# A change to a kernel

A Trainium2 kernel in raw Bass. Each change is traced through the code before it is run; then its result is given, and at the end why.

## The inputs

From the reference program:

~~~python
kernel_name = 'mk_flamingo_gated_d1_seqx_r4_f0c29f'
~~~

The reference program's inputs, by name, type and shape:

~~~text
x: float32 [64, 128, 512]
ctx_2048: float32 [64, 128, 512]
g_xattn: float32 [1]
g_ffn: float32 [1]
L0_xattn_Wh: float32 [4, 128, 128]
L0_xattn_wg_w: float32 [512, 512]
L0_xattn_wo_w: float32 [512, 512]
L0_xattn_gn_gamma: float32 [512]
L0_xattn_gn_beta: float32 [512]
L0_ffn_gate_w: float32 [1408, 512]
L0_ffn_up_w: float32 [1408, 512]
L0_ffn_down_w: float32 [512, 1408]
L0_ffn_gate_s: float32 [1408]
L0_ffn_up_s: float32 [1408]
L0_ffn_down_s: float32 [512]
~~~

## The kernel

This version passes the check below. Parts that the changes do not touch are left out, as marked.

~~~python
import numpy as np
import concourse.bass as bass
from concourse import mybir
from contextlib import ExitStack
B, S, D, H, HD, NI = 64, 128, 512, 4, 128, 11
INTER = NI * 128
NG = B // 4
LATE = B - 4
NS = 8
NP = (NG - NS) // 2
SEMAPHORES = (
# ... lines 12 to 18 stand in the diff
    + ["p1", "p2", "p3", "p4", "p5", "p6", "p7", "p1c", "p5c", "sa", "sb", "oph", "hsh"]
    + ["sand", "opt", "opl", "oplp", "hsl", "u2", "c12", "c21", "c22", "ha", "hb"]
# ... lines 21 to 27 stand in the diff
        self.engine, self.s, self.seen = engine, s, {}
    def wait_ge(self, name, value):
        if self.seen.get(name, 0) < value:
            self.seen[name] = value
            self.engine.wait_ge(self.s[name], value)
def ctl(g, h):
    return 4 * g + h - 1
# ... lines 35 to 41 stand in the diff
    return len(PARTS) * m + n + 1
# ... lines 43 to 48 left out
def gated_layer(nc, x, ctx_t, wh, wh_t, wg, wo, gate_t, up_t, down_t, cols, rows, decay, eye, out):
    f32, f32r, u32, i32 = mybir.dt.float32, mybir.dt.float32r, mybir.dt.uint32, mybir.dt.int32
# ... lines 51 to 53 left out
    stack = ExitStack()
    with stack:
        def sb(name, shape, dt=f32):
            return stack.enter_context(nc.sbuf_tensor(name, shape, dt))
        def f(ap):
            return ap.bitcast(f32)
        at = {}
        def placed(name, shape, dt=f32):
            at[name] = -(-nc.sbuf_base // 32) * 32
            return sb(name, shape, dt)
        def over(name, base, kib, shape, dt=f32):
            return nc.alloc_sbuf_tensor_at(name, shape, dt, offset=at[base] + int(1024 * kib))
# ... lines 66 to 68 left out
        wgs = [xreg[:, 2048 * i:2048 * i + 2048].rearrange("p (k n) -> p k n", k=4) for i in range(2)]
# ... lines 70 to 74 left out
        tbuf = misc[:, 0:1024].rearrange("p (t n) -> p t n", t=2)
        wyt = [placed(f"wyt{i}", [128, 4, 256], f32r) for i in range(2)]
        turned = [placed(f"turned{i}", [128, 4, 256]) for i in range(2)]
        down = xreg[:, 0:NI * 512].rearrange("p (i n) -> p i n", i=NI)
        a_sb = [placed(f"a{i}", [128, 512], f32r) for i in range(2)]
        xbuf = placed("xbuf", [128, 2, 512])
# ... lines 81 to 86 left out
        xnt = [[part(16 * b + 8 * i, 512, k=4) for i in range(2)] for b in range(2)]
# ... lines 88 to 101 left out
        xr = placed("xr", [128, 8, 512])
# ... lines 103 to 110 stand in the diff
        mv = sb("mv", [128, 8, 2])
        rs = sb("rs", [128, 8])
        st2 = sb("st2", [128, 4, 6])
        mv2 = sb("mv2", [128, 8, 2])
# ... lines 115 to 126 stand in the diff
        fb = over("fb", "reg", 60, [128, 2, 4, 256])
        hall = over("hall", "reg", 0, [128, NI, 1024])
        hsp = [[over(f"hsp{b}{part}", "wyt0", 11 * b + 5.5 * part, [128, NI, 128], f32r) for part in range(2)] for b in range(2)]
        wbuf = [over(f"wbuf{i}", *place, [128, 2, 7, 128], f32r) for i, place in enumerate((("reg", 52), ("raw", 0), ("xr", 0)))]
        p1b = [over(f"p1b{i}", "xn", 2 * i, [128, 512]) for i in range(2)]
# ... lines 132 to 138 stand in the diff
        ptb = stack.enter_context(nc.psum_tensor("ptb", [128, 4, 128], f32))
# ... lines 140 to 146 stand in the diff
        wy_s = nc.dram_tensor("wy_scratch", [2, 128, D], f32, kind="Internal").ap()
        x2_s = nc.dram_tensor("x2_scratch", [B // 2, 2, 128, D], f32, kind="Internal").ap()
# ... lines 149 to 170 left out
        def down_bank(t):
            if t < 4 * NS:
                return banks[2 * ((15 * (t // 4) + 11 + t % 4) % 2)]
            return py(t)
# ... lines 175 to 178 left out
        def bank_y(t):
            return of_ps(0, 1) if t in (1, 3) else ptb[:, :, :]
# ... lines 181 to 184 left out
        def pw(t):
            return pyb[:, :] if t < LATE else banks[2 + t % 2]
# ... lines 187 to 192 left out
        def wyt_of(t):
# ... lines 194 to 199 stand in the diff
            return x2t[i][:, :, 256 * (q % 2):256 * (q % 2) + 256]
        s = {name: stack.enter_context(nc.semaphore(f"s_{name}")) for name in SEMAPHORES}
        block = stack.enter_context(nc.Block())
        @block.sync
        def _(e):
# ... lines 205 to 219 left out
            def v_store(t):
                p.wait_ge("vev", t + 1)
# ... lines 222 to 228 stand in the diff
                at = 1408 * (c - 8) + 704 * half
                e.dma_start(stg[:, :], down_flat[:, at:at + 704]).then_inc(s["lowld"], 16)
            def v_load(q):
                if q >= 4:
                    p.wait_ge("vlop", q - 3)
                elif q:
                    p.wait_ge("vlo", q)
                else:
                    p.wait_ge("ctlo", ctl(NG - 1, 3))
# ... lines 238 to 252 stand in the diff
                else:
                    p.wait_ge("xn", 2 * q + 58)
# ... lines 255 to 260 left out
            def residual(q):
# ... lines 262 to 264 left out
                else:
                    p.wait_ge("wolo", 4)
                    p.wait_ge("alo", 1)
                e.dma_start(xr[:, 4 + 2 * (q % 2):6 + 2 * (q % 2), :], x1_s[:, 2 * q:2 * q + 2, :]).then_inc(s[f"res{q % 2}"], 16)
# ... lines 269 to 279 stand in the diff
            def sums_store(u):
                k, half = divmod(u, 2)
# ... lines 282 to 288 stand in the diff
                    e.dma_start(ws_s[:, :, k, o, :].rearrange("j p n -> p j n"),
                                src[row + 128 * k:row + 128 * k + 128, :].rearrange("p (j n) -> p j n", n=128)).then_inc(s["gst"], 16)
            def weights_in(n):
                if n < 3:
                    p.wait_ge("sst", 64)
                    p.wait_ge("gst", 96)
# ... lines 295 to 301 stand in the diff
                    p.wait_ge("x1s1", 16 * (B // 4))
# ... lines 303 to 305 left out
            def pair_in(q):
                p.wait_ge("x2s", 16 * (q - 1))
                if q < 2 * NS + 4:
                    p.wait_ge("wo", B)
                else:
                    p.wait_ge("opl", 5 * ((q - 2 * NS) // 4))
                to = fb if q % 4 < 2 else fa
                blocks_in(x2_s[q], to[:, q % 2, :, :], "x2l")
            def blocks_in(scratch, dst, name):
                src = scratch.rearrange("t (u r) (c a j) -> a r c (t u) j", u=4, c=4, a=4)
# ... lines 316 to 326 stand in the diff
# ... lines 327 to 335 left out
            e.dma_start(xr[:, 7, :].rearrange("p (h n) -> p h n", h=4), wh.rearrange("h d e -> d h e")).then_inc(s["whr2"], 16)
            ct_load(0, 0)
            x_load(2)
# ... lines 339 to 345 stand in the diff
# ... lines 346 to 349 left out
                if g < 12:
                    if g >= 8:
                        p.wait_ge(f"scr{g % 2}", 16 * (g // 2))
                    src, dst, _ = chunks[g]
# ... lines 354 to 401 left out
# ... lines 402 to 411 stand in the diff
# ... lines 412 to 416 left out
            for g in range(NS):
                for step in range(15):
# ... lines 419 to 426 left out
# ... lines 427 to 451 stand in the diff
                            for q in range(4):
                                pair_in(2 * NS + q)
# ... lines 454 to 457 left out
            out_store(2 * NS - 1)
            for m in range(NP):
# ... lines 460 to 468 stand in the diff
                        residual(q)
                        residual(q + 1)
                    if n and j and n + 2 < NI * NP:
# ... lines 472 to 477 stand in the diff
# ... lines 478 to 487 left out
        def _(e):
# ... lines 489 to 515 left out
            def v_hi(q):
# ... lines 517 to 523 left out
                e.copy(vs_of(q)[0], raw[:, 0:2, :]).then_inc(s["vhi"])
            def wo_hi(k):
# ... lines 526 to 545 stand in the diff
                e.copy(x2_pair(q, 0), turned[1][:, :, :]).then_inc(s["tb2h"])
# ... lines 547 to 651 left out
            p.wait_ge("cols", 16)
# ... lines 653 to 663 stand in the diff
            x2_hi(1)
            w_out(LATE + 3)
# ... lines 666 to 676 stand in the diff
                    if step < 11:
                        silu(g, step)
# ... lines 679 to 686 stand in the diff
            for m in range(NP):
# ... lines 688 to 704 left out
        def _(e):
# ... lines 706 to 723 left out
                e.tensor_tensor(xt_to(t, 1), bank_x(t), f(xt_to(t, 0)), ALU.subtract).then_inc(s["tbxe"])
# ... lines 725 to 732 left out
                e.tensor_tensor(wgs[1][:, k, :], tmp[:, k, :], f(wgs[0][:, k, :]), ALU.subtract).then_inc(s["wglo"])
# ... lines 734 to 741 left out
            def low_bits(src, name):
                p.wait_ge("ones", 3)
                for other, count in checks.items():
                    p.wait_ge(other, count)
                width = src.shape[-1]
                e.scalar_tensor_tensor(lowacc[:, 0:width], src.bitcast(u32), 0xFFF, lowacc[:, 0:width],
                                       ALU.bitwise_and, ALU.bitwise_or).then_inc(s[name])
                checks[name] += 1
            def low_weights(c, half):
# ... lines 751 to 753 left out
                else:
                    p.wait_ge("lowld", 16 * (2 * c + half - 15))
                    low_bits(stg[:, :], "and")
# ... lines 757 to 763 stand in the diff
            def wo_lo(k):
# ... lines 765 to 806 stand in the diff
                p.wait_ge("tg", 1)
                e.scalar_tensor_tensor(xr[:, t % 4, :], py(t), tg[:, 0:1], xr[:, t % 4, :], ALU.mult, ALU.add).then_inc(s["x1"])
            def stats2(t):
                p.wait_ge("x1", t + 1)
                e.bn_stats(st2[:, t % 4, :], xr[:, t % 4, :]).then_inc(s["st2"])
                p.wait_ge("st2", t + 1)
                e.bn_aggr(mv2[:, t % 8, :], st2[:, t % 4, :]).then_inc(s["mv2"])
            def norm2(t):
# ... lines 815 to 823 stand in the diff
            def x2_lo(t):
                p.wait_ge("tb2h", t + 1)
                e.tensor_tensor(x2_to(t, 1), bank_y(t), f(x2_to(t, 0)), ALU.subtract).then_inc(s["tb2e"])
            def x2_blocks(t):
                p.wait_ge("xn2", t + 1)
                if t >= 6:
                    p.wait_ge("x2s", 16 * (t // 2 - 2))
                e.transpose(xbuf[:, t % 2, :], xn[:, t % 2, :]).then_inc(s["x2b"])
# ... lines 832 to 920 left out
            def hidden(g, j):
# ... lines 922 to 924 left out
                e.scalar_tensor_tensor(tmp[:, m % 3, :], banks[2 * (n % 2) + 1], colsb[:, NI + j:NI + j + 1], tmp[:, m % 3, :],
                                       ALU.mult, ALU.mult).then_inc(s["h"])
            def finish(t):
# ... lines 928 to 934 stand in the diff
                e.tensor_tensor(xr[:, 4 + t % 4, :], xr[:, 4 + t % 4, :], yb, ALU.add).then_inc(s["of"])
# ... lines 936 to 1020 left out
            e.scalar_tensor_tensor(xr[:, 7, :], xr[:, 7, :], -1.0, xr[:, 7, :], ALU.mult, ALU.max).then_inc(s["ad"])
            p.wait_ge("ad", 2)
            e.tensor_scalar(a_sb[0][:, :], xr[:, 7, :], 1.0, None, ALU.max).then_inc(s["ahi"])
# ... lines 1024 to 1027 left out
            e.tensor_copy(flag[:, :], ptb[0:1, 0, 0:1]).then_inc(s["flag"])
            wo_lo(0)
            wo_lo(1)
# ... lines 1031 to 1052 stand in the diff
            norm2(0)
# ... lines 1054 to 1064 left out
            x2_lo(2)
# ... lines 1066 to 1076 stand in the diff
                        hidden(g, step - 1)
                    if step == 0 and g:
# ... lines 1079 to 1085 stand in the diff
                    if g == NS - 1 and step >= 11:
# ... lines 1087 to 1109 stand in the diff
                            stats2(t + 1)
            for m in range(NP):
# ... lines 1112 to 1122 left out
                    hidden_b(n)
# ... lines 1124 to 1132 stand in the diff
            p = Program(e, s)
            powers = [0]
            def power(dst, var, eps, name):
# ... lines 1136 to 1151 stand in the diff
                    p.wait_ge("v", 4 * g - 4)
# ... lines 1153 to 1156 left out
            def v_pair_lo(q):
                p.wait_ge("vhi", q + 1)
# ... lines 1159 to 1176 stand in the diff
            def p15(n):
# ... lines 1178 to 1192 left out
                e.tensor_tensor(hid[1][:, m % 11, :], tmp[:, m % 3, :], f(hid[0][:, m % 11, :]), ALU.subtract).then_inc(s["hlo"])
# ... lines 1194 to 1227 left out
            y_rstd(3)
            rstd2(0)
# ... lines 1230 to 1252 stand in the diff
            for m in range(NP):
# ... lines 1254 to 1262 left out
        def _(e):
            p = Program(e, s)
            def three(dst, lhs, rhs, k, n):
                for i, (a, b) in enumerate(((0, 0), (0, 1), (1, 0))):
                    last = e.matmul(dst, lhs[a], rhs[b], start=(k == 0 and i == 0), stop=(k == n - 1 and i == 2))
                return last
            def four(bank, src):
                for k in range(4):
                    last = e.transpose(bank[:, k, :], src[:, 128 * k:128 * k + 128], ident[:, :])
                return last
# ... lines 1273 to 1285 left out
            def v(t, half):
# ... lines 1287 to 1295 left out
                for h in (2 * half, 2 * half + 1):
                    for n, (i, q) in enumerate(((0, 0), (1, 0), (0, 1))):
                        last = e.matmul(ps[t % 2][:, h, :, :], ct[g % 2][i][:, h, 128 * b:128 * b + 128],
                                        wh_and_z(q, h, b), start=(n == 0), stop=(n == 2))
# ... lines 1300 to 1308 stand in the diff
                    p.wait_ge("vev", B)
# ... lines 1310 to 1337 stand in the diff
                    p.wait_ge("tbwe", t + 3)
# ... lines 1339 to 1394 left out
            def seven(exact, n):
# ... lines 1396 to 1417 left out
# ... lines 1418 to 1424 stand in the diff
# ... lines 1425 to 1453 left out
            def first_groups(exact):
                for g in range(NS):
                    for step in range(15):
# ... lines 1457 to 1463 stand in the diff
                            up_mm(exact, g, step)
# ... lines 1465 to 1468 left out
            wt = xr[:, 6, :].rearrange("p (h n) -> p h n", h=4)
            for h in range(4):
                last = e.matmul(pz[0][:, 128 * h:128 * h + 128], wt[:, h, :], wt[:, h, :], start=True, stop=True)
# ... lines 1472 to 1517 left out
# ... lines 1518 to 1532 stand in the diff
# ... lines 1533 to 1554 left out
def kernel(x, ctx_2048, g_xattn, g_ffn, L0_xattn_Wh, L0_xattn_wg_w, L0_xattn_wo_w, L0_xattn_gn_gamma, L0_xattn_gn_beta,
# ... lines 1556 to 1560 left out
    def laid(a):
        return _np.ascontiguousarray(a)
    c = {k: _np.asarray(v) for k, v in dict(
        x=x, ctx=ctx_2048, gx=g_xattn, gf=g_ffn, wh=L0_xattn_Wh, wg=L0_xattn_wg_w, wo=L0_xattn_wo_w,
        gamma=L0_xattn_gn_gamma, beta=L0_xattn_gn_beta, gw=L0_ffn_gate_w, uw=L0_ffn_up_w, dw=L0_ffn_down_w,
        gs=L0_ffn_gate_s, us=L0_ffn_up_s, ds=L0_ffn_down_s).items()}
    arrays = {
# ... lines 1568 to 1573 left out
        "in_gate_t": laid(c["gw"].T),
        "in_up_t": laid(c["uw"].T),
# ... lines 1576 to 1583 stand in the diff
    nc = _bacc.Bacc("TRN2", target_bir_lowering=False, num_devices=1, dynamic_dma_scratch_size=256)
    args = [nc.dram_tensor(n, a.shape, _mybir.dt.from_np(a.dtype), kind="ExternalInput").ap() for n, a in arrays.items()]
# ... lines 1586 to 1589 left out
~~~

## The check

Each version is built for the chip and then run in the instruction-level simulator with its race detector on. The run must end, and the outputs must be finite and agree with the reference within bounds. A version can fail by a data race, a semaphore race, a deadlock, NaN or inf, wrong values, a read of memory that it has not written, or a refusal by the build. The simulator fills memory that was never written with NaN and refuses most reads of bytes that still belong to an earlier tile.

## Change 1, to the kernel above

~~~diff
--- before.py
+++ after.py
@@ -12,7 +12,7 @@
     ["xf", "eye", "whr", "whr2", "wgr", "cols", "rows", "dec", "wor", "wor3", "dld", "outb", "lowld", "vld"]
     + [f"xl{i}" for i in range(4)]
     + [f"{name}{i}" for name in ("ct", "vst", "wst", "wl", "xa", "x1s", "res", "out") for i in range(2)]
-    + ["wys0", "wys1", "wyl", "x2s", "x2l"]
+    + ["wys", "wyl", "x2s", "x2l"]
     + ["scr0", "scr1", "wld0", "wld1"]
     + ["ones", "eps", "rs", "rs2", "cthi", "ctlo", "sadd", "p15"]
     + ["wq0", "wq1", "wq2", "sst", "gst"]
@@ -21,7 +21,7 @@
     + ["G", "tbx", "tbw", "tb2", "z", "v", "w", "lows", "o", "wo", "gm", "um", "dn"]
     + ["tbxh", "tbwh", "tb2h", "Ghi", "whhi", "cthf", "zhi", "wghi", "vev", "wev", "vhi", "wohi", "tg", "si", "hhi"]
     + ["st", "mv", "xn", "tbxe", "tbwe", "tb2e", "Glo", "whlo", "ctlf", "zlo", "wglo", "acc", "and", "low", "lowm"]
-    + ["ad", "ahi", "alo", "flag", "vlo", "vlop", "wolo", "y1", "y2", "wy", "wylo", "wyb", "x2b", "x1", "st2", "mv2", "xn2", "ds", "h", "hlo"]
+    + ["ad", "ahi", "alo", "flag", "vlo", "vlop", "wolo", "nm", "nr", "aff", "wm", "wylo", "wyb", "x2b", "x1", "st2", "mv2", "nm2", "xn2", "ds", "h", "hlo"]
     + ["oe", "of"])
 class Program:
     def __init__(self, engine, s):
@@ -35,7 +35,7 @@
 def first_step(q):
     return 7 * (q - 3) // 2 + 1 if q > 2 else -2
 def pieces(n):
-    return [(q, n - first_step(q)) for q in range(2, B // 2) if 0 <= n - first_step(q) <= 12]
+    return [(q, n - first_step(q)) for q in range(2, B // 2) if 0 <= n - first_step(q) <= 11]
 PARTS = [(0, 0, 5), (1, 0, 5), (0, 5, 9), (1, 5, 9), (0, 9, NI), (1, 9, NI)] + [(i, *part) for i in range(2, 8) for part in ((0, 5), (5, NI))]
 def parts_with(m, i, unit):
     n = [k for k, (tile, first, end) in enumerate(PARTS) if tile == i and first <= unit < end][0]
@@ -103,8 +103,9 @@
         xn = placed("xn", [128, 2, 512])
         tmp = sb("tmp", [128, 4, 512])
         raw = placed("raw", [128, 4, 512])
-        colsb = sb("colsb", [128, 2 * NI + 2])
-        rowsb = sb("rowsb", [128, 3, 512])
+        colsb = sb("colsb", [128, 2 * NI + 10])
+        ds = sb("ds", [128, 512])
+        nbuf = placed("nbuf", [128, 2, 512])
         ident = sb("ident", [128, 128])
         tg = sb("tg", [128, 2])
         st = sb("st", [128, 4, 6])
@@ -115,12 +116,13 @@
         rs2 = sb("rs2", [128, 8])
         lowm = sb("lowm", [128, 1])
         ones = sb("ones", [128, 1])
-        nhalf = sb("nhalf", [128, 1])
+        nhalf = sb("nhalf", [128, 2])
+        nm = sb("nm", [128, 8])
+        nm2 = sb("nm2", [128, 8])
         flag = sb("flag", [1, 1], i32)
-        gamma, beta, ds = rowsb[:, 0, :], rowsb[:, 1, :], rowsb[:, 2, :]
         yb = tmp[:, 3, :]
-        sums = over("sums", "wyt0", 0, [128, 6, 4, 128])
-        lowacc = over("lowacc", "wyt0", 12, [128, 768], u32)
+        sums = [over(f"sums{i}", "wyt0", 12 * i, [128, 6, 4, 128]) for i in range(2)]
+        lowacc = over("lowacc", "nbuf", 0, [128, 768], u32)
         units = [("gate", 4 * i) for i in range(11)] + [("reg", 68 + 4 * i) for i in range(3)]
         oper = [[over(f"op{i}{part}", *units[2 * i + part], [128, 2, 512], f32r) for part in range(2)] for i in range(7)]
         fa = over("fa", "reg", 44, [128, 2, 4, 256])
@@ -132,7 +134,7 @@
         p5b = [over(f"p5b{i}", "misc", 2 * i, [128, 512]) for i in range(2)]
         u2b = over("u2b", "reg", 80, [128, 512])
         c12b = over("c12b", "reg", 82, [128, 512])
-        c22b, c21b = gamma, beta
+        c22b, c21b = nbuf[:, 0, :], nbuf[:, 1, :]
         ps = [stack.enter_context(nc.psum_tensor(f"ps{i}", [128, 4, 2, 128], f32)) for i in range(2)]
         banks = [p[:, 2 * i:2 * i + 2, :, :].rearrange("p a b n -> p (a b n)") for p in ps for i in range(2)]
         po = stack.enter_context(nc.psum_tensor("po", [128, 2, 2, 256], f32))
@@ -140,7 +142,7 @@
         pyb = stack.enter_context(nc.psum_tensor("pyb", [128, 512], f32))
         pz = [po[:, i, :, :].rearrange("p a n -> p (a n)") for i in range(2)]
         v_s = nc.dram_tensor("v_scratch", [128, B, D], f32, kind="Internal").ap()
-        w_s = nc.dram_tensor("w_scratch", [128, B, D], f32, kind="Internal").ap()
+        w_s = nc.dram_tensor("w_scratch", [NG, 128, 4, 512], f32, kind="Internal").ap()
         gate_s = nc.dram_tensor("gate_scratch", [D, INTER], f32, kind="Internal").ap()
         up_s = nc.dram_tensor("up_scratch", [D, INTER], f32, kind="Internal").ap()
         down_s = nc.dram_tensor("down_scratch", [INTER, D], f32, kind="Internal").ap()
@@ -194,6 +196,10 @@
             if t in (1, 3):
                 return wyt_first
             return [w[:, :, 128 * (t % 2):128 * (t % 2) + 128] for w in wyt]
+        def wt_of(q):
+            return xbuf[:, :, :].rearrange("p t (k n) -> p (t k) n", n=256) if q == 1 else raw[:, 2:4, :].rearrange("p t (k n) -> p (t k) n", n=256)
+        def tile_of(pair, t):
+            return pair[:, :, 128 * (t % 2):128 * (t % 2) + 128]
         def wo_from(k):
             return xr[:, 4 + k, :] if k < 3 else stg[:, 0:512]
         def x2_pair(q, i):
@@ -222,7 +228,7 @@
                 e.dma_start(v_s[:, t, :], tmp[:, 2 + t % 2, :]).then_inc(s[f"vst{t % 2}"], 16)
             def w_store(t):
                 p.wait_ge("wev", t + 1)
-                e.dma_start(w_s[:, t, :], tmp[:, t % 2, :]).then_inc(s[f"wst{t % 2}"], 16)
+                e.dma_start(w_s[t // 4, :, t % 4, :], tmp[:, t % 2, :]).then_inc(s[f"wst{t % 2}"], 16)
             def low_load(c, half):
                 n = 2 * c + half
                 p.wait_ge("and", n)
@@ -238,15 +244,19 @@
                 p.wait_ge("vst0", 16 * (q + 1))
                 p.wait_ge("vst1", 16 * (q + 1))
                 e.dma_start(raw[:, 0:2, :], v_s[:, 2 * q:2 * q + 2, :]).then_inc(s["vld"], 16)
-            def w_load(t):
-                if t >= 6:
-                    p.wait_ge("wyb", t - 5)
-                elif t >= 2:
-                    p.wait_ge("tbw", t - 1)
-                else:
+            def w_load(q):
+                if q == 0:
                     p.wait_ge("ctlo", ctl(NG - 1, 3))
-                p.wait_ge(f"wst{t % 2}", 16 * (t // 2 + 1))
-                e.dma_start(raw[:, 2 + t % 2, :], w_s[:, t, :]).then_inc(s[f"wl{t % 2}"], 16)
+                elif q == 1:
+                    p.wait_ge("sst", 64)
+                    p.wait_ge("sand", 16)
+                elif q == 2:
+                    p.wait_ge("tbwe", 2)
+                else:
+                    p.wait_ge("wylo", q - 2)
+                p.wait_ge("wst0", 32 * (q // 2 + 1))
+                p.wait_ge("wst1", 32 * (q // 2 + 1))
+                e.dma_start(wt_of(q), w_s[q // 2, :, :, 256 * (q % 2):256 * (q % 2) + 256]).then_inc(s[f"wl{q % 2}"], 16)
             def x_again(q):
                 if q >= 2:
                     p.wait_ge(f"x1s{q % 2}", 16 * (q // 2))
@@ -269,11 +279,9 @@
             def out_store(q):
                 p.wait_ge("of", 2 * q + 2)
                 e.dma_start(out_v[:, 2 * q:2 * q + 2, :], xr[:, 4 + 2 * (q % 2):6 + 2 * (q % 2), :]).then_inc(s[f"out{q % 2}"], 16)
-            def wy_out(t):
-                p.wait_ge("wyb", t - 3)
-                if t >= 6:
-                    p.wait_ge("wyl", 64 * (t // 2 - 2))
-                e.dma_start(wy_s[t % 2], tbuf[:, t % 2, :]).then_inc(s[f"wys{t % 2}"], 16)
+            def y_out(q):
+                p.wait_ge("wyb", 2 * q - 2)
+                e.dma_start(wy_s.rearrange("t p n -> p t n"), tbuf).then_inc(s["wys"], 16)
             def x2_out(q):
                 p.wait_ge("x2b", 2 * q - 2)
                 e.dma_start(x2_s[q].rearrange("t p n -> p t n"), xbuf[:, :, :]).then_inc(s["x2s"], 16)
@@ -282,7 +290,7 @@
                 j0, j1 = ((0, 6), (6, 11))[half]
                 p.wait_ge("sadd", 4 * u + 4)
                 e.dma_start(ws_s[j0:j1, :, k, S1:S4 + 1, :].rearrange("j p o n -> p j (o n)"),
-                            sums[:, 0:j1 - j0, :, :].rearrange("p j o n -> p j (o n)")).then_inc(s["sst"], 16)
+                            sums[u % 2][:, 0:j1 - j0, :, :].rearrange("p j o n -> p j (o n)")).then_inc(s["sst"], 16)
             def weights_copy(o):
                 src, row = {G1: (gate_s, 0), G2: (gate_s, 256), U2: (up_s, 256)}[o]
                 for k in range(2):
@@ -295,7 +303,7 @@
                 if n == 0:
                     p.wait_ge("o", B // 2)
                 if n == 1:
-                    p.wait_ge("wyb", B - 4)
+                    p.wait_ge("wylo", B // 2 - 2)
                     p.wait_ge("vlop", B // 2 - 3)
                 if n == 2:
                     p.wait_ge("x1s0", 16 * (B // 4))
@@ -316,11 +324,9 @@
                 for a in range(4):
                     to = dst[32 * a:32 * a + 32, :, :].rearrange("r c (x j) -> r c x j", j=32)
                     e.dma_start(to, src[a]).then_inc(s[name], 16)
-            def wy_in(q):
-                p.wait_ge("wys0", 16 * (q - 1))
-                p.wait_ge("wys1", 16 * (q - 1))
-                if q > 2:
-                    p.wait_ge("wylo", q - 2)
+            def y_in(q):
+                p.wait_ge("wys", 16 * (q - 1))
+                p.wait_ge(*(("wm", q + 2) if q > 2 else ("wm", 4)))
                 blocks_in(wy_s, turned[0], "wyl")
             def x2_in(q):
                 p.wait_ge("x2s", 16 * (q - 1))
@@ -339,7 +345,7 @@
             e.dma_start(tmp[:, :, :], wg.rearrange("(k p) n -> p k n", p=128)).then_inc(s["wgr"], 16)
             x_load(3)
             e.dma_start(colsb[:, :], cols).then_inc(s["cols"], 16)
-            e.dma_start(rowsb[:, :, :], rows).then_inc(s["rows"], 16)
+            e.dma_start(ds[:, :], rows).then_inc(s["rows"], 16)
             for g in range(NG):
                 more = g + 1 < NG
                 if g in (7, 9, 11, 13):
@@ -402,10 +408,6 @@
             w_store(LATE)
             w_store(LATE + 1)
             w_store(LATE + 2)
-            w_load(2)
-            w_load(3)
-            w_load(4)
-            w_load(5)
             w_store(LATE + 3)
             v_load(3)
             p.wait_ge("scr0", 96)
@@ -427,25 +429,21 @@
                     if g == 0 and 5 <= step < 8:
                         weights_copy((G1, G2, U2)[step - 5])
                     for q, piece in pieces(15 * g + step):
-                        if piece == 12:
+                        if piece == 11:
                             x2_out(q)
                             x1_store(q)
                         if piece == 3:
-                            wy_out(2 * q)
-                            if q + 1 < B // 2:
-                                w_load(2 * q + 2)
+                            y_out(q)
+                            y_in(q)
                         if piece == 2 and q + 2 < B // 2:
                             v_load(q + 2)
                         if piece == 4:
-                            wy_out(2 * q + 1)
-                            if q + 1 < B // 2:
-                                w_load(2 * q + 3)
-                            wy_in(q)
-                        if piece == 6:
+                            w_load(q)
+                        if piece == 5:
                             x_again(q)
-                    if g + 1 < NS and step == (9 if g else 11):
+                    if g + 1 < NS and step == (9 if g else 10):
                         x2_in(2 * g + 2)
-                    if g + 1 < NS and step == (12 if g else 14):
+                    if g + 1 < NS and step == (12 if g else 13):
                         x2_in(2 * g + 3)
                     if g == NS - 1:
                         if step == 5:
@@ -460,9 +458,6 @@
                 q = 2 * NS + 4 * m
                 for j in range(NI):
                     n = NI * m + j
-                    if j == 3 and m + 1 < NP:
-                        for i in range(4):
-                            pair_in(q + 4 + i)
                     if j == 2 and m:
                         out_store(q - 1)
                     if j == 6:
@@ -472,6 +467,8 @@
                         weights_in(n + 2)
                     if j == NI - 1 and m + 1 < NP:
                         weights_in(n + 3)
+                    if j in (2, 4, 6, 8) and m + 1 < NP:
+                        pair_in(q + 3 + j // 2)
                 out_store(q)
                 residual(q + 2)
                 out_store(q + 1)
@@ -526,20 +523,53 @@
                 p.wait_ge("wor" if k < 3 else "wor3", 16)
                 p.wait_ge("v", B - 4)
                 e.copy(wos[0][k], wo_from(k)).then_inc(s["wohi"])
+            def y_normal(t):
+                p.wait_ge("o", t // 2 + 1)
+                p.wait_ge("nm", t + 1 if t < 4 else t // 2 + 3)
+                p.wait_ge("mv", B + t // 2 * 2 + 2)
+                if t >= 6:
+                    p.wait_ge("wyb", t - 5)
+                elif t >= 2:
+                    p.wait_ge("tbw", t - 1)
+                e.activation(nbuf[:, t % 2, :].rearrange("p (a n) -> p a n", a=2), po[:, :, t % 2, :], ACT.Identity,
+                             bias=nm[:, t % 8:t % 8 + 1], scale=rs[:, t % 8:t % 8 + 1]).then_inc(s["nr"])
+            def affine(dst, src):
+                for k in range(4):
+                    last = e.activation(dst[:, k, :], src[:, k, :], ACT.Identity, bias=colsb[:, 2 * NI + 6 + k:2 * NI + 7 + k],
+                                        scale=colsb[:, 2 * NI + 2 + k:2 * NI + 3 + k])
+                last.then_inc(s["aff"])
+            def y_affine(t):
+                p.wait_ge("cols", 16)
+                p.wait_ge("tbw", t + 1)
+                if t >= 2:
+                    p.wait_ge("wm", t - 1)
+                affine(tile_of(turned[0], t), bank_y(t))
+            def y_pair_affine(q):
+                p.wait_ge("wyl", 64 * (q - 1))
+                affine(turned[0], turned[0])
             def wy_hi(t):
-                p.wait_ge("tbw", t + 1)
+                p.wait_ge("wm", t + 1)
                 if t == 1:
                     p.wait_ge("w", LATE)
                 elif t:
                     p.wait_ge("wo", {2: 1, 3: 2}.get(t, t))
-                e.copy(wyt_of(t)[0][:, :, :], bank_y(t)).then_inc(s["tbwh"])
+                e.copy(wyt_of(t)[0][:, :, :], tile_of(wt_of(t // 2), t)).then_inc(s["tbwh"])
+            def norm2_pair(q):
+                for t in (2 * q, 2 * q + 1):
+                    p.wait_ge("nm2", q - 1)
+                    if t >= 6:
+                        p.wait_ge("x2b", t - 5)
+                    else:
+                        p.wait_ge("tb2", t - 1)
+                    e.activation(xn[:, t % 2, :], xr[:, t % 4, :], ACT.Identity, bias=nm2[:, t % 8:t % 8 + 1],
+                                 scale=rs2[:, t % 8:t % 8 + 1]).then_inc(s["xn2"])
             def x2_hi(t):
                 p.wait_ge("tb2", t + 1)
                 e.copy(x2_to(t, 0), bank_y(t)).then_inc(s["tb2h"])
             def wy_pair_hi(q):
-                p.wait_ge("wyl", 64 * (q - 1))
+                p.wait_ge("wm", q + 3)
                 p.wait_ge("wo", 2 * q if q > 2 else 3)
-                e.copy(wyt[0][:, :, :], turned[0][:, :, :]).then_inc(s["tbwh"])
+                e.copy(wyt[0][:, :, :], wt_of(q)).then_inc(s["tbwh"])
             def x2_pair_hi(q):
                 p.wait_ge("x2l", 64 * (q - 1))
                 p.wait_ge("um", 11 * (q // 2))
@@ -653,11 +683,19 @@
             e.activation(tg[:, :], colsb[:, 2 * NI:2 * NI + 2], ACT.Tanh).then_inc(s["tg"])
             v_hi(1)
             w_out(LATE)
+            y_normal(0)
+            y_normal(1)
             w_out(LATE + 1)
             w_out(LATE + 2)
+            y_affine(0)
+            y_affine(1)
             wy_hi(0)
+            y_normal(2)
             wy_hi(1)
+            y_normal(3)
+            y_affine(2)
             wy_hi(2)
+            y_affine(3)
             wy_hi(3)
             v_hi(2)
             x2_hi(0)
@@ -666,11 +704,13 @@
             x2_hi(2)
             x2_hi(3)
             v_hi(3)
+            y_normal(4)
+            y_normal(5)
             for g in range(NS):
                 for step in range(15):
                     if 1 <= step <= 11:
                         hidden_hi(11 * g + step - 1)
-                    if g + 1 < NS and step == (11 if g else 12):
+                    if g + 1 < NS and step == 11:
                         x2_pair_hi(2 * g + 2)
                     if g + 1 < NS and step == (13 if g else 14):
                         x2_pair_hi(2 * g + 3)
@@ -679,8 +719,15 @@
                     for q, piece in pieces(15 * g + step):
                         if piece == 0 and q + 1 < B // 2:
                             v_hi(q + 1)
+                        if piece == 1:
+                            y_normal(2 * q)
+                            y_normal(2 * q + 1)
+                        if piece == 5:
+                            y_pair_affine(q)
                         if piece == 6:
                             wy_pair_hi(q)
+                        if piece == 9:
+                            norm2_pair(q)
                     if g == NS - 1 and step >= 11:
                         for k in ((0, 1, 2), (3,), (4, 5), (6,))[step - 11]:
                             operand_hi(0, k)
@@ -757,7 +804,7 @@
             def low_sums(u, quarter):
                 p.wait_ge("sadd", 4 * u + 4)
                 n = (768, 640)[u % 2]
-                low_bits(sums[:, :, :, :].rearrange("p j o n -> p (j o n)")[:, n * quarter:n * quarter + n], "sand")
+                low_bits(sums[u % 2][:, :, :, :].rearrange("p j o n -> p (j o n)")[:, n * quarter:n * quarter + n], "sand")
             def v_lo(q):
                 p.wait_ge("vhi", q + 1)
                 e.tensor_tensor(vs_of(q)[1], raw[:, 0:2, :], f(vs_of(q)[0]), ALU.subtract).then_inc(s["vlo"])
@@ -765,42 +812,33 @@
                 p.wait_ge("wohi", k + 1)
                 p.wait_ge("v", B)
                 e.tensor_tensor(wos[1][k], wo_from(k), f(wos[0][k]), ALU.subtract).then_inc(s["wolo"])
-            def halves(ap):
-                return ap.rearrange("p (a n) -> p a n", a=2)
             def y_stats(t):
                 p.wait_ge("o", t // 2 + 1)
                 e.bn_stats(st[:, t % 4, :], po[:, :, t % 2, :]).then_inc(s["st"])
                 p.wait_ge("st", B + t + 1)
                 e.bn_aggr(mv[:, t % 8, :], st[:, t % 4, :]).then_inc(s["mv"])
             yb_read = [("vst1", 16 * (B // 2))]
-            def y_to(t):
-                return yb if t < 4 else tbuf[:, t % 2, :]
-            def y_scaled(t):
-                p.wait_ge("mv", B + t + 1)
-                p.wait_ge("rows", 16)
-                if t < 4:
-                    p.wait_ge(*yb_read[0])
-                    yb_read[0] = ("wy", t + 1)
-                elif t < 6:
+            def y_blocks(t):
+                p.wait_ge("nr", t + 1)
+                if t >= 6:
+                    p.wait_ge("wys", 16 * (t // 2 - 2))
+                else:
                     p.wait_ge("alo", 1)
                     p.wait_ge("wolo", 4)
-                else:
-                    p.wait_ge(f"wys{t % 2}", 16 * (t // 2 - 2))
-                e.scalar_tensor_tensor(halves(y_to(t)), po[:, :, t % 2, :], mv[:, t % 8, 0:1], halves(gamma), ALU.subtract,
-                                       ALU.mult).then_inc(s["y1"])
-            def y_second(t):
-                p.wait_ge("y1", t + 1)
-                p.wait_ge("rs", B + t + 1)
-                e.scalar_tensor_tensor(y_to(t), y_to(t), rs[:, t % 8:t % 8 + 1], beta, ALU.mult, ALU.add).then_inc(s["y2"])
-                p.wait_ge("y2", t + 1)
-                p.wait_ge(f"wl{t % 2}", 16 * (t // 2 + 1))
-                e.tensor_tensor(raw[:, 2 + t % 2, :], raw[:, 2 + t % 2, :], y_to(t), ALU.mult).then_inc(s["wy"])
+                e.transpose(tbuf[:, t % 2, :], nbuf[:, t % 2, :]).then_inc(s["wyb"])
+            def wy_mul(t):
+                p.wait_ge("aff", t + 1)
+                p.wait_ge(f"wl{t // 2 % 2}", 16)
+                wt = tile_of(wt_of(t // 2), t)
+                e.tensor_tensor(wt, wt, tile_of(turned[0], t), ALU.mult).then_inc(s["wm"])
+            def wy_pair_mul(q):
+                p.wait_ge("aff", q + 3)
+                p.wait_ge(f"wl{q % 2}", 16 * (q // 2 + 1))
+                e.tensor_tensor(wt_of(q), wt_of(q), turned[0][:, :, :], ALU.mult).then_inc(s["wm"])
             def wy_lo(t):
                 p.wait_ge("tbwh", t + 1)
-                e.tensor_tensor(wyt_of(t)[1][:, :, :], bank_y(t), f(wyt_of(t)[0][:, :, :]), ALU.subtract).then_inc(s["tbwe"])
-            def wy_blocks(t):
-                p.wait_ge("wy", t + 1)
-                e.transpose(tbuf[:, t % 2, :], raw[:, 2 + t % 2, :]).then_inc(s["wyb"])
+                e.tensor_tensor(wyt_of(t)[1][:, :, :], tile_of(wt_of(t // 2), t), f(wyt_of(t)[0][:, :, :]),
+                                ALU.subtract).then_inc(s["tbwe"])
             def x1(t):
                 p.wait_ge("wo", t + 1)
                 p.wait_ge(f"xa{t // 2 % 2}", 16 * (t // 4 + 1))
@@ -815,9 +853,7 @@
                 p.wait_ge("rs2", t + 1)
                 p.wait_ge("mv2", t + 1)
                 p.wait_ge("x1", t + 1)
-                if t >= 6:
-                    p.wait_ge("x2b", t - 5)
-                elif t >= 2:
+                if t >= 2:
                     p.wait_ge("tb2", t - 1)
                 e.tensor_scalar(xn[:, t % 2, :], xr[:, t % 4, :], mv2[:, t % 8, 0:1], rs2[:, t % 8:t % 8 + 1],
                                 ALU.subtract, ALU.mult).then_inc(s["xn2"])
@@ -928,7 +964,7 @@
                 p.wait_ge("dn", t + 1)
                 p.wait_ge("ds", 1)
                 p.wait_ge(*yb_read[0])
-                e.tensor_tensor(yb, down_bank(t), ds, ALU.mult).then_inc(s["oe"])
+                e.tensor_tensor(yb, down_bank(t), ds[:, :], ALU.mult).then_inc(s["oe"])
                 yb_read[0] = ("of", t + 1)
                 p.wait_ge("oe", t + 1)
                 p.wait_ge(f"res{t // 2 % 2}", 16 * (t // 4 + 1))
@@ -1031,22 +1067,18 @@
             v_lo(1)
             y_stats(0)
             y_stats(1)
-            y_scaled(0)
-            y_second(0)
-            y_scaled(1)
             wo_lo(2)
             wo_lo(3)
-            y_second(1)
+            wy_mul(0)
+            wy_mul(1)
             wy_lo(0)
             y_stats(2)
             y_stats(3)
-            y_scaled(2)
             wy_lo(1)
-            y_second(2)
+            wy_mul(2)
             x1(0)
-            y_scaled(3)
             wy_lo(2)
-            y_second(3)
+            wy_mul(3)
             stats2(0)
             x1(1)
             wy_lo(3)
@@ -1066,11 +1098,9 @@
             x2_lo(3)
             p.wait_ge("rows", 16)
             p.wait_ge("tg", 1)
-            e.tensor_scalar(ds, ds, tg[:, 1:2], None, ALU.mult).then_inc(s["ds"])
+            e.tensor_scalar(ds[:, :], ds[:, :], tg[:, 1:2], None, ALU.mult).then_inc(s["ds"])
             y_stats(4)
-            y_scaled(4)
             y_stats(5)
-            y_scaled(5)
             for g in range(NS):
                 for step in range(15):
                     if 1 <= step <= 11:
@@ -1079,7 +1109,7 @@
                         finish(4 * g - 1)
                     if step >= 12:
                         finish(4 * g + step - 12)
-                    if g + 1 < NS and step == (11 if g else 12):
+                    if g + 1 < NS and step == 11:
                         x2_pair_lo(2 * g + 2)
                     if g + 1 < NS and step == (13 if g else 14):
                         x2_pair_lo(2 * g + 3)
@@ -1087,23 +1117,20 @@
                         prepare(0, step - 11)
                     for q, piece in pieces(15 * g + step):
                         t = 2 * q
-                        if piece == 11:
+                        if piece == 10:
+                            x2_blocks(t)
                             x2_blocks(t + 1)
-                        if piece == 10:
-                            norm2(t)
-                            norm2(t + 1)
-                            x2_blocks(t)
-                        if piece in (2, 3):
-                            y_second(t + piece - 2)
-                            wy_blocks(t + piece - 2)
+                        if piece == 6:
+                            wy_pair_mul(q)
+                        if piece == 2:
+                            y_blocks(t)
+                            y_blocks(t + 1)
+                        if piece == 0:
+                            y_stats(t)
+                            y_stats(t + 1)
                     for q, piece in pieces(15 * g + step):
                         t = 2 * q
-                        if piece in (0, 1):
-                            y_stats(t + piece)
-                            y_scaled(t + piece)
-                    for q, piece in pieces(15 * g + step):
-                        t = 2 * q
-                        if piece == 9:
+                        if piece == 8:
                             x1(t)
                             stats2(t)
                             x1(t + 1)
@@ -1124,9 +1151,9 @@
                 c21(n)
                 hidden_a(n)
                 for i in range(7):
+                    finish(t + i)
                     if m + 1 < NP:
                         prepare_beside(m + 1, i)
-                    finish(t + i)
             finish(B - 1)
         @block.gpsimd
         def _(e):
@@ -1136,16 +1163,35 @@
                 e.tensor_scalar(dst, var, eps, None, ALU.add).then_inc(s["eps"])
                 powers[0] += 1
                 p.wait_ge("eps", powers[0])
-                e.tensor_tensor(dst, dst, nhalf[:, :], ALU.pow).then_inc(s[name])
+                e.tensor_tensor(dst, dst, nhalf[:, 0:dst.shape[-1]], ALU.pow).then_inc(s[name])
+            def minus_mean(dst, mean, std, name):
+                e.tensor_tensor(dst, mean, std, ALU.mult).then_inc(s["eps"])
+                powers[0] += 1
+                p.wait_ge("eps", powers[0])
+                e.tensor_scalar(dst, dst, -1.0, None, ALU.mult).then_inc(s[name])
             def rstd(t):
                 p.wait_ge("mv", t + 1)
                 power(rs[:, t % 8:t % 8 + 1], mv[:, t % 8, 1:2], 1e-5, "rs")
             def y_rstd(t):
                 p.wait_ge("mv", B + t + 1)
                 power(rs[:, t % 8:t % 8 + 1], mv[:, t % 8, 1:2], 1e-3, "rs")
+                p.wait_ge("rs", B + t + 1)
+                minus_mean(nm[:, t % 8:t % 8 + 1], mv[:, t % 8, 0:1], rs[:, t % 8:t % 8 + 1], "nm")
+            def y_rstd_pair(q):
+                i = 2 * q % 8
+                p.wait_ge("mv", B + 2 * q + 2)
+                power(rs[:, i:i + 2], mv[:, i:i + 2, 1], 1e-3, "rs")
+                p.wait_ge("rs", B + q + 3)
+                minus_mean(nm[:, i:i + 2], mv[:, i:i + 2, 0], rs[:, i:i + 2], "nm")
             def rstd2(t):
                 p.wait_ge("mv2", t + 1)
                 power(rs2[:, t % 8:t % 8 + 1], mv2[:, t % 8, 1:2], 1e-5, "rs2")
+            def rstd2_pair(q):
+                i = 2 * q % 8
+                p.wait_ge("mv2", 2 * q + 2)
+                power(rs2[:, i:i + 2], mv2[:, i:i + 2, 1], 1e-5, "rs2")
+                p.wait_ge("rs2", q + 3)
+                minus_mean(nm2[:, i:i + 2], mv2[:, i:i + 2, 0], rs2[:, i:i + 2], "nm2")
             def ct_split(g, h):
                 p.wait_ge(f"ct{h // 2}", 16 * (g + 1))
                 if g >= 2:
@@ -1159,18 +1205,19 @@
                 e.tensor_tensor(vs_of(q)[1], raw[:, 0:2, :], f(vs_of(q)[0]), ALU.subtract).then_inc(s["vlop"])
             def wy_pair_lo(q):
                 p.wait_ge("tbwh", q + 3)
-                e.tensor_tensor(wyt[1][:, :, :], turned[0][:, :, :], f(wyt[0][:, :, :]), ALU.subtract).then_inc(s["wylo"])
+                e.tensor_tensor(wyt[1][:, :, :], wt_of(q), f(wyt[0][:, :, :]), ALU.subtract).then_inc(s["wylo"])
             def weight_sums(n):
                 u, o = divmod(n, 4)
                 k, half = divmod(u, 2)
                 cols = (slice(0, 768), slice(768, INTER))[half]
                 g1, g2, u1, u2 = [f(w[:, i, cols]).rearrange("p (j n) -> p j n", n=128)
                                   for w, i in ((gate, k), (gate, 2 + k), (up, k), (up, 2 + k))]
-                to = [sums[:, 0:(6, 5)[half], o, :] for o in range(4)]
+                to = [sums[u % 2][:, 0:(6, 5)[half], o, :] for o in range(4)]
                 p.wait_ge("wld0", 32 * (k + 1))
                 p.wait_ge("wld1", 32 * (k + 1))
-                p.wait_ge("sst", 16 * u)
-                p.wait_ge("sand", 4 * u)
+                if u >= 2:
+                    p.wait_ge("sst", 16 * (u - 1))
+                    p.wait_ge("sand", 4 * (u - 1))
                 p.wait_ge("sadd", n)
                 x, y, op = ((u1, u2, ALU.add), (to[0], g1, ALU.subtract), (g1, u1, ALU.subtract), (g2, to[1], ALU.subtract))[o]
                 e.tensor_tensor(to[o], x, y, op).then_inc(s["sadd"])
@@ -1230,23 +1277,21 @@
             rstd2(1)
             rstd2(2)
             rstd2(3)
-            y_rstd(4)
-            y_rstd(5)
+            y_rstd_pair(2)
             v_pair_lo(3)
             for g in range(NS):
                 for step in range(15):
                     if 1 <= step <= 11:
                         hidden_lo(11 * g + step - 1)
                     for q, piece in pieces(15 * g + step):
-                        if piece in (0, 1):
-                            y_rstd(2 * q + piece)
+                        if piece == 0:
+                            y_rstd_pair(q)
                         if piece == 1 and q + 1 < B // 2:
                             v_pair_lo(q + 1)
                         if piece == 7:
                             wy_pair_lo(q)
-                        if piece == 9:
-                            rstd2(2 * q)
-                            rstd2(2 * q + 1)
+                        if piece == 8:
+                            rstd2_pair(q)
                     if g == NS - 1 and step == 11:
                         operand_lo(0, 1)
                         operand_lo(0, 2)
@@ -1300,9 +1345,8 @@
                 if half:
                     last.then_inc(s["v"])
             def w(t):
-                p.wait_ge("tbxe", t + 1)
+                p.wait_ge("tbxe", 4 * (t // 4) + 4)
                 if t:
-                    p.wait_ge("wglo", 4)
                     p.wait_ge("wev", t - (1 if t >= LATE else 0))
                 if t >= LATE:
                     p.wait_ge("acc", B)
@@ -1310,28 +1354,28 @@
                 for k in range(4):
                     if t == 0:
                         p.wait_ge("wglo", k + 1)
-                    last = three(pw(t), [q[:, k, 128 * (t % 4):128 * (t % 4) + 128] for q in xnt[t // 4 % 2]],
-                                 [q[:, k, :] for q in wgs], k, 4)
+                    last = three(pw(t), [q[:, k, 128 * (t % 4):128 * (t % 4) + 128] for q in wgs],
+                                 [q[:, k, :] for q in xnt[t // 4 % 2]], k, 4)
                 last.then_inc(s["w"])
             def o(q):
                 p.wait_ge(*(("vlo", q + 1) if q < 3 else ("vlop", q - 2)))
                 p.wait_ge("alo", 1)
                 if q:
-                    p.wait_ge("y1", 2 * q)
+                    p.wait_ge("nr", 2 * q)
                 for h in range(4):
                     last = three(po[:, h // 2, :, 128 * (h % 2):128 * (h % 2) + 128], [a[:, h, :] for a in a_parts],
                                  [b[:, :, 128 * h:128 * h + 128] for b in vs_of(q)], 0, 1)
                 last.then_inc(s["o"])
-            def wy_t(t):
-                p.wait_ge("wy", t + 1)
+            def y_t(t):
+                p.wait_ge("nr", t + 1)
                 if t == 0:
                     p.wait_ge("tbxe", B)
                 if t == 1:
                     p.wait_ge("vev", B)
                     p.wait_ge("acc", B)
                 if t in (2, 3):
-                    p.wait_ge("tbwe", t - 1)
-                four(bank_y(t), raw[:, 2 + t % 2, :]).then_inc(s["tbw"])
+                    p.wait_ge("aff", t - 1)
+                four(bank_y(t), nbuf[:, t % 2, :]).then_inc(s["tbw"])
             def x2_t(t):
                 p.wait_ge("xn2", t + 1)
                 if t < 2:
@@ -1418,7 +1462,7 @@
                 if n >= 2:
                     p.wait_ge("c21", n - 1)
                 else:
-                    p.wait_ge("y1", B)
+                    p.wait_ge("nr", B)
                 if j == 0:
                     p.wait_ge("opl", 5 * m + 3)
                 add(p6, S2, T2, 0, 2).then_inc(s["p6"])
@@ -1457,7 +1501,7 @@
                         for q, piece in pieces(15 * g + step):
                             if piece == 0:
                                 o(q)
-                            if piece == 9:
+                            if piece == 8:
                                 wo_mm(2 * q, range(4))
                                 wo_mm(2 * q + 1, range(4))
                         if step < 11:
@@ -1518,15 +1562,15 @@
             o(0)
             w(LATE + 1)
             w(LATE + 2)
-            wy_t(0)
+            y_t(0)
             o(1)
-            wy_t(1)
+            y_t(1)
             wo_mm(0, range(4))
             wo_mm(1, (0, 1))
-            wy_t(2)
+            y_t(2)
             wo_mm(1, (2, 3))
             wo_mm(2, (0, 1))
-            wy_t(3)
+            y_t(3)
             wo_mm(2, (2, 3))
             wo_mm(3, (0, 1))
             x2_t(0)
@@ -1576,8 +1620,9 @@
         "in_down_t": laid(c["dw"].T),
         "in_cols": laid(_np.concatenate([c["gs"].reshape(NI, 128).T, c["us"].reshape(NI, 128).T,
                                          _np.broadcast_to(c["gx"][0:1], (128, 1)),
-                                         _np.broadcast_to(c["gf"][0:1], (128, 1))], axis=1)),
-        "in_rows": laid(_np.broadcast_to(_np.stack([c["gamma"], c["beta"], c["ds"]]), (128, 3, D))),
+                                         _np.broadcast_to(c["gf"][0:1], (128, 1)),
+                                         c["gamma"].reshape(4, 128).T, c["beta"].reshape(4, 128).T], axis=1)),
+        "in_rows": laid(_np.broadcast_to(c["ds"], (128, D))),
         "in_decay": decay_t(),
         "in_eye": _np.eye(128, dtype=_np.float32),
     }
~~~

### Trace

1. The diff, in order.
   - Semaphores: `wys0/wys1` become `wys`; `y1 y2 wy` go; `nm nr aff wm nm2` come. `pieces` runs 0 to 11.
   - SBUF: `rowsb` becomes `ds` plus `nbuf`; `colsb` grows by 8 columns; `nm`, `nm2` are new; `sums` is doubled over `wyt0`; `lowacc` and `c22b/c21b` lie on `nbuf`.
   - DRAM: `w_s` becomes `[NG,128,4,512]`. Helpers `wt_of`, `tile_of`.
   - Sync: `w_load` by pair; `wy_out/wy_in` become `y_out/y_in`; `pair_in` is spread out.
   - Scalar: `y_normal`, affine, `norm2_pair`. Vector: `y_blocks`, `wy_mul`, `wy_pair_mul`. GpSimd: paired rstd and minus-mean.
   - PE: `w` swaps operands, `y_t` reads `nbuf`; hooks move by a step. Inputs: gamma and beta become columns.

2. Transposed w. `w(t)` uses `wgs` columns `128*(t%4)` as stationary and 512 tokens of `xnt` as moving, so partitions are features of chunk t%4. `w_store` puts them in `w_s[t//4, :, t%4, :]`; `w_load(q)` reads `[128,4,256]`. `wt_of(1)` on `xbuf` groups 2*2 chunks of 256, also `[128,4,256]`. The shapes match. `tbxe >= 4*(t//4)+4` needs the whole group transposed; the PE order of those calls is left out. The dropped `wglo` wait for t>0 is covered by t=0's waits up to 4.

3. Affine columns. `colsb` has 2NI+10 = 32 columns: 22 scales, 2 gates, gamma at 24..27, beta at 28..31. `gamma.reshape(4,128).T` puts gamma[128k+p] at partition p, column k. That is what `four` gives in `bank[:, k, :]` and what `blocks_in` gives at 32a+r, chunk c. Scale and bias are `[128,1]` fp32, legal on ScalarE, whose activation is func(scale*in+bias).

4. Statistics counts. `nm`: four singles, then pair 2 makes 5; `y_normal(4)` asks 4//2+3 = 5. `rs` for pair 2 asks 64+5, matching. `nm2` for q=2 asks 1. `rs2` asks q+3 = 5 after four singles. `y_normal` waits `mv >= B + t//2*2 + 2`, so both VectorE statistics reads of `po` end before ScalarE reads its banks. `o(q)` waits `nr 2q`. That keeps TensorE out of those banks.

5. Opening order. Scalar: normals 0 and 1, affines 0 and 1, `wy_hi(0)`, `y_normal(2)`. The last needs `mv B+4`, which VectorE makes after `wy_lo(0)`, which needs `wy_hi(0)`: satisfied. `y_affine(2)` needs `tbw 3`; PE reaches `y_t(2)` after parts of `wo_mm(1)`, whose halves `wy_hi(1)` and `wy_lo(1)` precede. `y_t(2)` waits `aff 1`, so ptb has been read. No cycle appears.

6. Overlays. `lowacc` is on `nbuf`: `y_normal(0)` waits `mv`, made by VectorE after the flag copy. `sums[1]` spans 12 to 24 KiB from `wyt0`, namely `turned1`, `a0`, `a1`, `xbuf`. `w_load(1)` waits `sst 64` and `sand 16` before `xbuf`. Is the write of `a_sb` ordered after `sums_store(3)`? The lines around it and the store calls are left out.

7. `sst` in `weight_sums`: u=2 waits `sst >= 16`, while stores 0 and 1 may both be in flight on one semaphore, since u=1 no longer waits for store 0. The Trainium skill's DMA page says two DMAs sharing a semaphore can fill the count together. The placing of `sums_store` is left out, so this stays open as a possible fault.

8. `norm2_pair`, `xn`, `x2_blocks`: t=4 waits `tb2 3`, t=6 waits `x2b 1`. `x2_out(q)` waits `x2b 2q-2`, which covers tile 2q+1. `x2_out(2)` is at step 9, `x2_in(2)` at step 10, `x2_pair_hi(2)` at 11: in order.

9. `wt` and `turned[0]` reuse. `w_load(3)` waits `wylo 1`, after pair 2's GpSimd read, itself after `tbwh`. `wl0` for q=2 is 32, reached by loads 0 and 2. `y_in(3)` waits `wm 5`, after `wy_pair_mul(2)`. These hold.

10. `wy_s` reuse. The removed `wy_out` had `p.wait_ge("wyl", 64 * (t // 2 - 2))`: the previous pair's reads of `wy_s` had landed before it was overwritten. The new `y_out(q)` waits only `p.wait_ge("wyb", 2 * q - 2)`. Does `wyb` imply the old reads?
    - `y_blocks(2q)` waits `nr` and `wys 16*(q-2)`; the latter is the completion of the previous write, not of the reads in `y_in(q-1)`.
    - `nr` comes from ScalarE's `y_normal(2q)` at piece 1. ScalarE waits `wyl` for q-1 in `y_pair_affine(q-1)` at piece 5.
    - first_step: q=2 is -2, q=3 is 1, q=4 is 4, q=5 is 8. Where the gap is 4 (q=5), piece 5 of q=4 and piece 1 of q=5 share step 9, and the lower q runs first, so `wyl` is implied.
    - Where the gap is 3 (q=3), `y_normal(6)` is at step 2 and `y_pair_affine(2)` at step 3. The normal precedes the wait.

11. Other paths for q=3. VectorE runs `y_blocks(6)` at step 3 (piece 2), before `wy_pair_mul(2)` at step 4. Its `hidden(0,2)` at step 3 depends on a silu that ScalarE issued at step 2. Of the calls that are printed, Sync between `y_in(2)` at step 1 and `y_out(3)` at step 4 runs `w_load(2)` (`tbwe 2`, `wst`), `x_again(2)` (`x1s0 16` in what is printed) and `v_load(5)` (`vlop 2`). `vlop 2` rests on `v_hi(4)`, ScalarE at step 1. None rests on `wyl 64`. So the four reads of `wy_s` and the write by `y_out(3)` are unordered. Both are on the SP queue, but the Trainium skill's DMA page says DMAs through one queue are not ordered and nothing orders the 16 engines; the completion semaphore is the order available. The same recurs at q=4.

12. Tail. `pair_in` covers q+4..q+7 at j=2,4,6,8. `c21b/c22b` on `nbuf` follow `nr B`; their bodies are left out. `finish` now precedes `prepare_beside`; the PE order there is not printed.

13. Weighing. The missing `wyl` wait is a write-after-read hazard on `wy_scratch` visible in printed lines at q=3. The `sst` count comes earlier in time but its call sites are unseen. The forecast is a data race on the DRAM scratch between `y_in(2)` and `y_out(3)`. The remaining doubt is whether the check takes same-queue DMAs as ordered.

Verdict before the run: it fails with a data race (chance of passing: 35 in 100).

### Result

The version failed with a data race.

~~~text
RaceCondition: Single-core race (core 0)
WRITE(wy_scratch) without proper synchronization with prior op READ(wy_scratch) that updates s_wyl to 16, but this WRITE only waited on s_wyl >= 0. Both are SDMA packets (numbered per (queue, engine) ring, over the whole run, in the order their producers registered them): prior is packets on HWDGE queue of SP (qSPDynamicHW) engines 0,1,2,3,4,5,6,7,8,9,10,11,12,13,14,15 (#247 on engine 0); current is packets on HWDGE queue of SP (qSPDynamicHW) engines 0,1,2,3,4,5,6,7,8,9,10,11,12,13,14,15 (#256 on engine 0): the two DMAs spray these bytes over their engines differently (or the simulator does no [cut]
Prior Instruction I-580 :  SP DMACopy wait:S[s_wm]>=4 out=[dt.float32@turned0_set:[[1024, 32], [32, 32], [1, 32]]] in=[dt.float32@wy_scratch_set:[[128, 128], [16384, 8], [1, 32]]] queue=qSPDynamicHW mode=Copy oob_is_err=True cce_op=AluOpType.bypass single_packet=False ant_dge_precooked=False  update:S[s_wyl]+=16
Current Instruction I-600 :  SP DMACopy wait:S[s_wyb]>=4 out=[dt.float32@wy_scratch_set:[[512, 128], [65536, 2], [1, 512]]] in=[dt.float32@misc_set:[[1216, 128], [512, 2], [1, 512]]] queue=qSPDynamicHW mode=Copy oob_is_err=True cce_op=AluOpType.bypass single_packet=False ant_dge_precooked=True  update:S[s_wys]+=16
~~~

## Trying a fix

Steps 10 and 11 found this: prior I-580 is a `y_in(2)` read and current I-600 is `y_out(3)`, waiting only for `s_wyb` 4. The repair restores the dropped completion wait, `wyl >= 64 * (q - 2)`, at `y_out`, the sole writer of `wy_s`.

~~~diff
--- before.py
+++ after.py
@@ -282,4 +282,5 @@
             def y_out(q):
                 p.wait_ge("wyb", 2 * q - 2)
+                p.wait_ge("wyl", 64 * (q - 2))
                 e.dma_start(wy_s.rearrange("t p n -> p t n"), tbuf).then_inc(s["wys"], 16)
             def x2_out(q):
~~~

At q=3 the wait is for 64, all four reads of `y_in(2)`; at q=2 it is zero and emits nothing. The next reads are issued after the wait, so they cannot fill its count, and the awaited reads are already issued, so no cycle arises on SP. No space changes. The remaining doubt lies later in the run, in the tail: the reuse of `nbuf`, the spread `pair_in` calls and `finish` before `prepare_beside`, whose surroundings are left out. Chance of passing: 77 in 100.

The patched version passed the check.

The pass confirms that the restored wait orders each `y_out` behind the earlier reads of `wy_s`, and that the spread `pair_in` calls and the moved `finish` bring no objection from the check; the patched version was not run on a chip. The patch cures the fault and keeps all of the change. It gives up only the overlap of `y_out(q)` with the reads of pair q-1, which the kernel before the change did not have either.

## Why change 1 failed

The deciding rule comes from the Trainium skill's DMA page: a later descriptor's completion shows earlier reads done only within one queue of one engine, and nothing orders DMAs across the 16 engines. Before the change, `wy_out` was protected by `p.wait_ge("wyl", 64 * (t // 2 - 2))`. Without that order a chip could read pair 3's data for pair 2; that damage is not run.

The trace in hindsight. The cause is the one forecast. Steps 10 and 11 decided it, and they hold: the removed `wyl` wait, the gap of 3 steps between pairs 2 and 3, and the check of the other chains.

Step 11's `hidden(0,2)` path rests partly on bodies left out. Step 13's doubt about same-queue DMAs is settled for this pair: the checker does not take them as ordered.

Step 7's doubt, `sst >= 16` with stores 0 and 1 on one semaphore, is in lines that the patched version keeps. The checker did not object there. What a chip does is not run, and the store calls are not printed. Steps 6 and 12 also stop at left-out lines; the patched version passed with those parts of the change in place.

To carry over. When the stores to a reused DRAM scratch are rewritten, list the removed waits and check that each new store still comes after the completion of the scratch's earlier reads, through its own wait on their semaphore or through a chain of waits that includes one. A wait that the source buffer is filled does not replace it unless such a chain stands behind that wait, as at q=5 in step 10. A shared DMA queue does not replace it where the two DMAs spread the bytes differently over the engines.
